# A change to a kernel

A Trainium2 kernel in raw Bass. Each change is traced through the code before it is run; then its result is given, and at the end why.

## The inputs

From the reference program:

~~~python
kernel_name = 'mk_prb_d1_jaxref_r8_0ee447'
~~~

The reference program's inputs, by name, type and shape:

~~~text
L0_attn_hidden_states: float32 [8, 256, 512]
L0_attn_Wq: float32 [4096, 512]
L0_attn_bq: float32 [4096]
L0_attn_Wk: float32 [1024, 512]
L0_attn_bk: float32 [1024]
L0_attn_Wv: float32 [1024, 512]
L0_attn_bv: float32 [1024]
L0_attn_Wo: float32 [512, 4096]
L0_attn_M: float32 [8, 128, 128]
L0_attn_z: float32 [8, 128]
L0_ffn_w: int8 [512, 512]
L0_ffn_w_scale: float32 [512, 512]
L0_ffn_b: float32 [512]
~~~

## The kernel

This version passes the check below. Parts that the changes do not touch are left out, as marked.

~~~python
from contextlib import ExitStack
import concourse.bass as bass
from concourse import mybir
F32 = mybir.dt.float32
F32R = mybir.dt.float32r
I8 = mybir.dt.int8
I32 = mybir.dt.int32
ALU = mybir.AluOpType
ACT = mybir.ActivationFunctionType
AX = mybir.AxisListType
LN_EPS = 1e-5
DEN_EPS = 1e-6
def retrieval_and_dense(nc, x_d, Wq_d, bq_d, Wo_d, M_d, z_d, w_d, wscale_d, b_d, out_d):
    P = 128
    HID = x_d.shape[-1]
    G, D, _ = M_d.shape
    R = Wq_d.shape[0] // (G * D)
    K = HID // P
    E = G * D
    HALF = E // 2
    GH = G // 2
    NC = HID // P
    xr = x_d.rearrange("b s c -> (b s) c")
    T = xr.shape[0] // P
    AHEAD = 4
    LAG = 2
    SLOTS = 5
    PAIRS = (T - 2 - AHEAD) // 2
    EARLY = T - 2 * SLOTS
    assert P == D and HID == 512 and HALF == 512 and R == 4 and T == 16 and AHEAD < EARLY
# ... lines 31 to 33 left out
    bq_g = bq_d.rearrange("(g r d) -> g r d", r=R, d=D)[:, 0, :]
    with ExitStack() as ctx:
# ... lines 36 to 41 left out
        x = sb("x", [P, T, HID])
        xn = sb("xn", [P, HID])
        xT_hi = sb("xT_hi", [P, 2, K, P], F32R)
        xT_lo = sb("xT_lo", [P, 2, K, P], F32R)
        WqT_hi = sb("WqT_hi", [P, K, E], F32R)
        WqT_lo = sb("WqT_lo", [P, K, E], F32R)
        wd_hi = sb("wd_hi", [P, K, HID], F32R)
        wd_lo = sb("wd_lo", [P, K, HID], F32R)
        P_hi = sb("P_hi", [P, G, HID], F32R)
        P_lo = sb("P_lo", [P, G, HID], F32R)
        bq_b = sb("bq_b", [P, G, D])
        z_b = sb("z_b", [P, G, D])
        b_b = sb("b_b", [P, HID])
# ... lines 55 to 57 left out
        aT_hi = sb("aT_hi", [P, 2, G, P], F32R)
        aT_lo = sb("aT_lo", [P, 2, G, P], F32R)
        Wo_sum = sb("Wo_sum", [P, 2, G, D])
        WoT = sb("WoT", [P, 2, G, P])
        MT = sb("MT", [P, G, D])
        w_words = sb("w_words", [P, K, HID // 4], I32)
        w_i8 = w_words[:].bitcast(I8)
        ident = sb("ident", [P, P])
# ... lines 66 to 70 left out
        den = sb("den", [P, G])
        den_e = sb("den_e", [P, G])
        rden = sb("rden", [P, G])
        def stage(slot):
            return x[:, EARLY + 2 * slot:EARLY + 2 * slot + 2, :].rearrange("p t c -> p (t c)")
        wscale = a[:, 0:2, :].rearrange("p s (k n) -> p (s k) n", n=HID)
        M_sb = a[:, 3, :].rearrange("p (g e) -> p g e", g=G)
        def a_slot(t, parity):
            return 2 + parity if isinstance(t, int) and t < LAG else parity
        xT_ps = bank("xT_ps")
        q_ps = [bank("q0_ps"), bank("q1_ps")]
        dense_ps = bank("dense_ps")
        aT_ps = [bank("aT0_ps"), bank("aT1_ps")]
        spare_ps = bank("spare_ps")
        attn_ps = bank("attn_ps")
        setup_ps = [aT_ps[0], aT_ps[1], spare_ps, attn_ps]
        x_in = [sem(f"x_in{t}") for t in range(EARLY)]
        x_rest_in = sem("x_rest_in")
        stage_in = [sem(f"stage_in{s}") for s in range(SLOTS)]
        w_in, wscale_in, bq_in, z_in, b_in, M_in = (
            sem(n) for n in ("w_in", "wscale_in", "bq_in", "z_in", "b_in", "M_in"))
# ... lines 92 to 99 left out
        xT_lo_ready = sem("xT_lo_ready")
        setup_filled = sem("setup_filled")
        setup_copied = sem("setup_copied")
        setup_lo_ready = sem("setup_lo_ready")
        wd_ready = sem("wd_ready")
        wd_hi_ready = sem("wd_hi_ready")
        wd_lo_ready = sem("wd_lo_ready")
# ... lines 107 to 110 left out
        q_filled = sem("q_filled")
# ... lines 112 to 119 left out
        a_ready = sem("a_ready")
        xb_ready = sem("xb_ready")
        dense_filled = sem("dense_filled")
        dense_added = sem("dense_added")
        aT_filled = sem("aT_filled")
        aT_hi_ready = sem("aT_hi_ready")
        aT_lo_ready = sem("aT_lo_ready")
        attn_filled = sem("attn_filled")
        attn_added = sem("attn_added")
        stored = sem("stored")
        block = ctx.enter_context(nc.Block())
        WQ_USES = 2 * K
        M_USE = WQ_USES
# ... lines 133 to 138 stand in the diff
            return lo_uses_before(u + 1) > lo_uses_before(u)
        def from_tile(t, n):
            return t >= n if isinstance(t, int) else True
        def tile(t):
            return x[:, bass.ds(t, 1), :].rearrange("p a c -> p (a c)")
        def wait_x(eng, t, parity):
            if isinstance(t, int) and t < EARLY:
                eng.wait_ge(x_in[t], 16)
            else:
                eng.wait_ge(x_rest_in, 8 * (t - parity) - 8 * EARLY + 16)
        @block.sync
        def _(sp):
            def load_x(t):
                sp.dma_start(x[:, t, :], x_t[t]).then_inc(x_in[t], 16)
            def load_wq(i):
                sp.dma_start(stage(i).rearrange("p (g c) -> p g c", g=2),
                             wq_t[:, 2 * i:2 * i + 2, 0, :]).then_inc(stage_in[i], 16)
            def load_wo(k):
                n = k + 4
                c, q = k // 4, k % 4
                if n - SLOTS >= 4:
                    old = n - SLOTS - 4
                    sp.wait_ge(pool_summed if old % 2 == 0 else dve_summed, old // 2 + 1)
                elif n >= SLOTS:
                    sp.wait_ge(setup_filled, ((n - SLOTS) // 2 + 1) * K)
                sp.dma_start(stage(n % SLOTS),
# ... lines 165 to 184 stand in the diff
            for s in range(SLOTS):
                last = 4 * NC - SLOTS + s
                slot = (last + 4) % SLOTS
                assert slot == s
                sp.wait_ge(pool_summed if last % 2 == 0 else dve_summed, last // 2 + 1)
                t = EARLY + 2 * s
                sp.dma_start(x[:, t:t + 2, :], x_t[t:t + 2].rearrange("t p c -> p t c")
                             ).then_inc(x_rest_in, 16)
                sp.wait_ge(x_rest_in, 16 * (s + 1))
            with sp.Fori(0, T) as t:
                sp.wait_ge(attn_added, t + 1)
                sp.dma_start(out_t[bass.ds(t, 1)].rearrange("t p c -> p (t c)"), tile(t)).then_inc(stored, 16)
            sp.wait_ge(stored, 16 * T)
        @block.gpsimd
        def _(pool):
            def rstd_of(t, parity):
                pool.wait_ge(vareps_ready, t + 1)
                if from_tile(t, 2):
                    pool.wait_ge(xn_ready, t - 1)
                nc.gpsimd.tensor_tensor(rstd[:, parity, :], vareps[:, parity, :], neg_half[:], ALU.pow
                                        ).then_inc(rstd_ready, 1)
            def add_b(t):
                if isinstance(t, int) and t == 0:
                    pool.wait_ge(b_in, 16)
                pool.wait_ge(xn_ready, t + 1)
                nc.gpsimd.tensor_tensor(tile(t), tile(t), b_b[:], ALU.add).then_inc(xb_ready, 1)
            def times_z(t, parity, h):
                cols = slice(h * HALF, (h + 1) * HALF)
                if isinstance(t, int) and t == 0 and h == 0:
                    pool.wait_ge(z_in, 16)
                pool.wait_ge(s_ready, 2 * t + h + 1)
                nc.gpsimd.tensor_tensor(ebuf[:, parity, cols], tbuf[:, parity, cols],
                                        z_b[:].rearrange("p g d -> p (g d)")[:, cols], ALU.mult
                                        ).then_inc(sz_ready, 1)
            def sum_wo(c):
                for q in (0, 2):
                    k = 4 * c + q
                    n = k + 4
                    v = stage(n % SLOTS).rearrange("p (g u v d) -> p g u v d", g=2, u=2, v=2)
                    if c >= 2 and q == 0:
                        pool.wait_ge(setup_filled, wo_use(c - 2) + 2)
                    pool.wait_ge(stage_in[n % SLOTS], 16 * (n // SLOTS + 1))
                    nc.gpsimd.tensor_tensor(v[:, :, :, 0, :], v[:, :, :, 0, :], v[:, :, :, 1, :], ALU.add
                                            ).then_inc(pool_pairs, 1)
                    pool.wait_ge(pool_pairs, k // 2 + 1)
                    nc.gpsimd.tensor_tensor(Wo_sum[:, c % 2, 2 * q:2 * q + 2, :], v[:, :, 0, 0, :],
                                            v[:, :, 1, 0, :], ALU.add).then_inc(pool_summed, 1)
            nc.gpsimd.memset(neg_half[:], -0.5).then_inc(consts_set, 1)
            nc.gpsimd.memset(ident[:], 0.0).then_inc(consts_set, 1)
            pool.wait_ge(consts_set, 2)
            nc.gpsimd.affine_select(out=ident[:], in_=ident[:], compare_op=ALU.not_equal, fill=1.0,
# ... lines 236 to 256 stand in the diff
                act.wait_ge(xT_filled, t + 1)
                if from_tile(t, 2):
                    act.wait_ge(dense_filled, t - 1)
                nc.scalar.activation(xT_hi[:, parity, :, :].rearrange("p k r -> p (k r)"), xT_ps[:], ACT.Copy
                                     ).then_inc(xT_hi_ready, 1)
            def exp_of(t, parity, h):
                cols = slice(h * HALF, (h + 1) * HALF)
                act.wait_ge(q_biased, 2 * t + h + 1)
                if from_tile(t, 2):
                    act.wait_ge(den_ready, t - 1)
                nc.scalar.activation(ebuf[:, parity, cols], tbuf[:, parity, cols], ACT.Relu, scale=-1.0
                                     ).then_inc(qneg_ready, 1)
                act.wait_ge(qneg_ready, 2 * t + h + 1)
                nc.scalar.activation(ebuf[:, parity, cols], ebuf[:, parity, cols], ACT.Exp, scale=-1.0
                                     ).then_inc(exp_ready, 1)
            def copy_aT_hi(t, parity, h):
                act.wait_ge(aT_filled, 2 * t + h + 1)
                if from_tile(t, 2):
                    act.wait_ge(attn_filled, t - 1)
                nc.scalar.activation(aT_hi[:, parity, h * GH:(h + 1) * GH, :].rearrange("p g r -> p (g r)"),
# ... lines 277 to 335 stand in the diff
                wait_x(dve, t, parity)
                nc.vector.bn_stats(stats[:], tile(t)).then_inc(stats_set, 1)
            def mean_and_variance(t, parity):
                nc.vector.bn_aggr(meanvar[:, parity, :], stats[:]).then_inc(meanvar_ready, 1)
            def variance_eps(t, parity):
                dve.wait_ge(meanvar_ready, t + 1)
                if from_tile(t, 2):
                    dve.wait_ge(rstd_ready, t - 1)
                nc.vector.tensor_scalar_add(vareps[:, parity, :], meanvar[:, parity, 1:2], LN_EPS
                                            ).then_inc(vareps_ready, 1)
            def normalise(t, parity):
                dve.wait_ge(rstd_ready, t + 1)
                if from_tile(t, 1):
                    dve.wait_ge(xT_filled, t)
                nc.vector.tensor_scalar(xn[:], tile(t), meanvar[:, parity, 0:1], rstd[:, parity, :],
                                        ALU.subtract, ALU.mult).then_inc(xn_ready, 1)
            def split_xT_lo(t, parity):
                dve.wait_ge(xT_hi_ready, t + 1)
                if from_tile(t, 2):
                    dve.wait_ge(dense_filled, t - 1)
                nc.vector.tensor_tensor(xT_lo[:, parity, :, :].rearrange("p k r -> p (k r)"), xT_ps[:],
                                        xT_hi[:, parity, :, :].rearrange("p k r -> p (k r)").bitcast(F32),
# ... lines 358 to 364 stand in the diff
                if isinstance(t, int) and t == 0 and h == 0:
                    dve.wait_ge(bq_in, 16)
                dve.wait_ge(q_filled, 2 * t + h + 1)
                nc.vector.tensor_tensor(tbuf[:, parity, cols], q_ps[h][:],
                                        bq_b[:].rearrange("p g d -> p (g d)")[:, cols], ALU.add
                                        ).then_inc(q_biased, 1)
            def make_s(t, parity, h):
                cols = slice(h * HALF, (h + 1) * HALF)
                dve.wait_ge(exp_ready, 2 * t + h + 1)
                nc.vector.scalar_tensor_tensor(tbuf[:, parity, cols], tbuf[:, parity, cols], 0.0,
                                               ebuf[:, parity, cols], ALU.max, ALU.add).then_inc(s_ready, 1)
            def denominator(t, parity):
                dve.wait_ge(sz_ready, 2 * t + 2)
                nc.vector.reduce_sum(den[:], ebuf[:, parity, :].rearrange("p (g d) -> p g d", g=G), AX.X
                                     ).then_inc(den_ready, 1)
                dve.wait_ge(den_ready, t + 1)
                nc.vector.tensor_scalar_add(den_e[:], den[:], DEN_EPS).then_inc(den_e_ready, 1)
                dve.wait_ge(den_e_ready, t + 1)
                nc.vector.reciprocal(rden[:], den_e[:]).then_inc(rden_ready, 1)
            def make_a(t, parity):
                if isinstance(t, int) and t == 1:
                    dve.wait_ge(setup_filled, M_USE + 2)
                if isinstance(t, int) and t in (2, 3):
                    dve.wait_ge(wd_hi_ready, 2)
                if from_tile(t, 4):
                    dve.wait_ge(aT_filled, 2 * t - 2)
                dve.wait_ge(rden_ready, t + 1)
                nc.vector.tensor_tensor(a[:, a_slot(t, parity), :].rearrange("p (g d) -> p g d", g=G),
                                        tbuf[:, parity, :].rearrange("p (g d) -> p g d", g=G),
                                        rden[:].unsqueeze(2).to_broadcast([P, G, D]), ALU.mult
                                        ).then_inc(a_ready, 1)
            def add_dense(t):
                dve.wait_ge(dense_filled, t + 1)
                dve.wait_ge(xb_ready, t + 1)
                nc.vector.tensor_tensor(tile(t), dense_ps[:], tile(t), ALU.add).then_inc(dense_added, 1)
            def split_aT_lo(t, parity, h):
                gs = slice(h * GH, (h + 1) * GH)
                dve.wait_ge(aT_hi_ready, 2 * t + h + 1)
                if from_tile(t, 2):
                    dve.wait_ge(attn_filled, t - 1)
                nc.vector.tensor_tensor(aT_lo[:, parity, gs, :].rearrange("p g r -> p (g r)"), aT_ps[h][:],
                                        aT_hi[:, parity, gs, :].rearrange("p g r -> p (g r)").bitcast(F32),
                                        ALU.subtract).then_inc(aT_lo_ready, 1)
            def add_attn(t):
                dve.wait_ge(attn_filled, t + 1)
                dve.wait_ge(dense_added, t + 1)
                nc.vector.tensor_tensor(tile(t), attn_ps[:], tile(t), ALU.add).then_inc(attn_added, 1)
            def sum_wo(c):
                for q in (1, 3):
                    k = 4 * c + q
                    n = k + 4
                    v = stage(n % SLOTS).rearrange("p (g u v d) -> p g u v d", g=2, u=2, v=2)
                    if c >= 2 and q == 1:
                        dve.wait_ge(setup_filled, wo_use(c - 2) + 2)
                    dve.wait_ge(stage_in[n % SLOTS], 16 * (n // SLOTS + 1))
                    nc.vector.tensor_tensor(v[:, :, :, 0, :], v[:, :, :, 0, :], v[:, :, :, 1, :], ALU.add
                                            ).then_inc(dve_pairs, 1)
                    dve.wait_ge(dve_pairs, k // 2 + 1)
                    nc.vector.tensor_tensor(Wo_sum[:, c % 2, 2 * q:2 * q + 2, :], v[:, :, 0, 0, :],
                                            v[:, :, 1, 0, :], ALU.add).then_inc(dve_summed, 1)
            def P_split(c):
# ... lines 426 to 451 stand in the diff
                add_bias(t, parity, 0)
                if stats_ahead:
                    mean_and_variance(t + 2, parity)
# ... lines 455 to 503 stand in the diff
                if isinstance(t, int) and t == 0:
                    pe.wait_ge(consts_set, 3)
                pe.wait_ge(xn_ready, t + 1)
                if from_tile(t, 1):
                    pe.wait_ge(xT_lo_ready, t)
# ... lines 509 to 539 stand in the diff
                    if from_tile(t, 1):
                        pe.wait_ge(aT_lo_ready, 2 * t - 1 + h)
                    for i in range(GH):
                        g = h * GH + i
                        last = nc.tensor.transpose(aT_ps[h][:, i * P:(i + 1) * P],
# ... lines 545 to 557 stand in the diff
                        pe.wait_ge(setup_copied, u - 3)
# ... lines 559 to 574 stand in the diff
                    transposes(M_USE + h, [M_sb[:, h * GH + i, :] for i in range(GH)])
            def transpose_wo(c):
                pe.wait_ge(pool_summed, 2 * c + 2)
                pe.wait_ge(dve_summed, 2 * c + 2)
                for h in range(2):
                    transposes(wo_use(c) + h, [Wo_sum[:, c % 2, h * GH + i, :] for i in range(GH)])
            def product_P(c):
                for h in range(2):
                    u = wo_use(c) + 2 + h
                    pe.wait_ge(setup_copied, wo_use(c) + h + 1)
# ... lines 585 to 631 stand in the diff
def kernel(**inputs):
    import numpy as np
    import concourse.bacc as bacc
    from concourse.bass_utils import run_bass_kernel_spmd
    nc = bacc.Bacc("TRN2", target_bir_lowering=False, num_devices=1)
    arrays, args = {}, []
    for name in _INS:
        v = np.ascontiguousarray(inputs[name])
        if v.dtype == np.int8:
            v = v.view(np.int32)
        arrays[f"in_{name}"] = v
        args.append(nc.dram_tensor(f"in_{name}", v.shape, mybir.dt.from_np(v.dtype), kind="ExternalInput").ap())
# ... lines 644 to 648 left out
~~~

## The check

Each version is built for the chip and then run in the instruction-level simulator with its race detector on. The run must end, and the outputs must be finite and agree with the reference within bounds. A version can fail by a data race, a semaphore race, a deadlock, NaN or inf, wrong values, a read of memory that it has not written, or a refusal by the build. The simulator fills memory that was never written with NaN and refuses most reads of bytes that still belong to an earlier tile.

## Change 1, to the kernel above

~~~diff
--- before.py
+++ after.py
@@ -133,6 +133,8 @@
         def wo_use(c):
             return M_USE + 2 + 4 * c
         USES = wo_use(NC)
+        def setup_bank(u):
+            return setup_ps[u % 4 if u < USES - 2 else u - USES + 4]
         def lo_uses_before(u):
             return sum(1 for v in range(u) if v < WQ_USES or (v >= wo_use(0) and (v - wo_use(0)) % 4 >= 2))
         def has_lo(u):
@@ -165,20 +167,22 @@
                              Wo_d[c * P:(c + 1) * P, q * 2 * R * D:(q + 1) * 2 * R * D]
                              ).then_inc(stage_in[n % SLOTS], 16)
             load_x(0)
-            for i in range(4):
-                load_wq(i)
+            load_wq(0)
+            load_wq(1)
             load_x(1)
+            load_wq(2)
+            load_wq(3)
+            sp.dma_start(bq_b[:], bq_g.unsqueeze(0).to_broadcast([P, G, D])).then_inc(bq_in, 16)
             sp.dma_start(w_words[:], w_d.rearrange("(k p) n -> p k n", p=P)).then_inc(w_in, 16)
             sp.dma_start(wscale, wscale_d.rearrange("(k p) n -> p k n", p=P)).then_inc(wscale_in, 16)
-            sp.dma_start(bq_b[:], bq_g.unsqueeze(0).to_broadcast([P, G, D])).then_inc(bq_in, 16)
             load_x(2)
             sp.dma_start(z_b[:], z_d.unsqueeze(0).to_broadcast([P, G, D])).then_inc(z_in, 16)
-            sp.dma_start(M_sb, M_d.rearrange("g d e -> d g e")).then_inc(M_in, 16)
             sp.dma_start(b_b[:], b_d.unsqueeze(0).to_broadcast([P, HID])).then_inc(b_in, 16)
             load_x(3)
+            sp.dma_start(M_sb, M_d.rearrange("g d e -> d g e")).then_inc(M_in, 16)
             for k in range(4 * NC):
                 load_wo(k)
-                if k == 5:
+                if k == 4:
                     load_x(4)
                 if k == 9:
                     load_x(5)
@@ -236,21 +240,30 @@
                                     base=0, pattern=[[-1, P]], channel_multiplier=1).then_inc(consts_set, 1)
             rstd_of(0, 0)
             rstd_of(1, 1)
-            def q_step(t, parity, stats_ahead=True):
-                if stats_ahead:
-                    rstd_of(t + 2, parity)
+            def s_times_z(t, parity):
+                for h in range(2):
+                    times_z(t, parity, h)
+            for t in range(2):
                 add_b(t)
-                for h in range(2):
-                    times_z(t, parity, h)
-            for t in range(AHEAD):
-                q_step(t, t % 2)
-                sum_wo(t)
+                s_times_z(t, t)
+                rstd_of(t + 2, t)
+            sum_wo(0)
+            for t in range(2, AHEAD):
+                rstd_of(t + 2, t % 2)
+                add_b(t)
+                sum_wo(2 * t - 3)
+                s_times_z(t, t % 2)
+                if t == 2:
+                    sum_wo(2)
             with pool.Fori(0, PAIRS) as i:
-                t = AHEAD + 2 * i
                 for j in range(2):
-                    q_step(t + j, j)
+                    t = AHEAD + 2 * i + j
+                    rstd_of(t + 2, j)
+                    add_b(t)
+                    s_times_z(t, j)
             for t in range(T - 2, T):
-                q_step(t, t % 2, stats_ahead=False)
+                add_b(t)
+                s_times_z(t, t % 2)
         @block.scalar
         def _(act):
             def copy_xT_hi(t, parity):
@@ -277,59 +290,67 @@
                                      aT_ps[h][:], ACT.Copy).then_inc(aT_hi_ready, 1)
             def copy_setup(u, out):
                 act.wait_ge(setup_filled, u + 1)
-                nc.scalar.activation(out, setup_ps[u % 4][:].rearrange("p (g c) -> p g c", g=4), ACT.Copy
+                nc.scalar.activation(out, setup_bank(u)[:].rearrange("p (g c) -> p g c", g=4), ACT.Copy
                                      ).then_inc(setup_copied, 1)
+            def exps_of(t, parity):
+                for h in range(2):
+                    exp_of(t, parity, h)
+            def copy_wd_hi():
+                for j in range(2):
+                    ks = slice(j * K // 2, (j + 1) * K // 2)
+                    act.wait_ge(wd_ready, j + 1)
+                    nc.scalar.activation(wd_hi[:, ks, :], wscale[:, ks, :], ACT.Copy).then_inc(wd_hi_ready, 1)
+            def copy_wo(c):
+                if c >= 2:
+                    act.wait_ge(setup_filled, wo_use(c - 2) + 4)
+                for h in range(2):
+                    copy_setup(wo_use(c) + h, WoT[:, c % 2, h * GH:(h + 1) * GH, :])
+            def copy_P_hi(c):
+                for h in range(2):
+                    copy_setup(wo_use(c) + 2 + h, P_hi[:, h * GH:(h + 1) * GH, c * P:(c + 1) * P])
+            def copy_a(t, parity):
+                for h in range(2):
+                    copy_aT_hi(t, parity, h)
             copy_xT_hi(0, 0)
             for u in range(WQ_USES):
                 h, k = u // K, u % K
                 copy_setup(u, WqT_hi[:, k, h * HALF:(h + 1) * HALF].rearrange("p (g c) -> p g c", g=4))
-            def q_step(t, parity, next_x=True):
-                if next_x:
-                    copy_xT_hi(t + 1, 1 - parity)
-                for h in range(2):
-                    exp_of(t, parity, h)
-            for t in range(AHEAD):
-                copy_xT_hi(t + 1, (t + 1) % 2)
-                if t == 0:
-                    for j in range(2):
-                        ks = slice(j * K // 2, (j + 1) * K // 2)
-                        act.wait_ge(wd_ready, j + 1)
-                        nc.scalar.activation(wd_hi[:, ks, :], wscale[:, ks, :], ACT.Copy).then_inc(wd_hi_ready, 1)
-                exp_of(t, t % 2, 0)
-                if t > 0:
-                    c = t - 1
-                    if c >= 2:
-                        act.wait_ge(setup_filled, wo_use(c - 2) + 4)
-                    for h in range(2):
-                        copy_setup(wo_use(c) + h, WoT[:, c % 2, h * GH:(h + 1) * GH, :])
-                exp_of(t, t % 2, 1)
-                if t == 0:
-                    for h in range(2):
-                        copy_setup(M_USE + h, MT[:, h * GH:(h + 1) * GH, :])
-                else:
-                    for h in range(2):
-                        copy_setup(wo_use(c) + 2 + h, P_hi[:, h * GH:(h + 1) * GH, c * P:(c + 1) * P])
-            c = NC - 1
-            act.wait_ge(setup_filled, wo_use(c - 2) + 4)
+            copy_xT_hi(1, 1)
+            exps_of(0, 0)
+            copy_wd_hi()
+            exps_of(1, 1)
             for h in range(2):
-                copy_setup(wo_use(c) + h, WoT[:, c % 2, h * GH:(h + 1) * GH, :])
-            for h in range(2):
-                copy_setup(wo_use(c) + 2 + h, P_hi[:, h * GH:(h + 1) * GH, c * P:(c + 1) * P])
-            def o_step(t, parity):
-                for h in range(2):
-                    copy_aT_hi(t, parity, h)
-            for t in range(LAG):
-                o_step(t, t % 2)
+                copy_setup(M_USE + h, MT[:, h * GH:(h + 1) * GH, :])
+            copy_xT_hi(2, 0)
+            copy_xT_hi(3, 1)
+            exp_of(2, 0, 0)
+            copy_wo(0)
+            exp_of(2, 0, 1)
+            copy_P_hi(0)
+            copy_xT_hi(4, 0)
+            exp_of(3, 1, 0)
+            copy_wo(1)
+            exp_of(3, 1, 1)
+            copy_P_hi(1)
+            copy_wo(2)
+            copy_P_hi(2)
+            copy_wo(3)
+            copy_a(0, 0)
+            copy_P_hi(3)
+            copy_a(1, 1)
+            copy_a(2, 0)
             with act.Fori(0, PAIRS) as i:
-                t = AHEAD + 2 * i
                 for j in range(2):
-                    o_step(t + j - LAG, j)
-                    q_step(t + j, j)
+                    t = AHEAD + 2 * i + j
+                    copy_xT_hi(t + 1, 1 - j)
+                    exps_of(t, j)
+                    copy_a(t - 1, 1 - j)
             for t in range(T - 2, T):
-                o_step(t - LAG, t % 2)
-                q_step(t, t % 2, next_x=t + 1 < T)
-            for t in range(T - LAG, T):
-                o_step(t, t % 2)
+                if t + 1 < T:
+                    copy_xT_hi(t + 1, (t + 1) % 2)
+                exps_of(t, t % 2)
+                copy_a(t - 1, (t - 1) % 2)
+            copy_a(T - 1, (T - 1) % 2)
         @block.vector
         def _(dve):
             def statistics(t, parity):
@@ -358,7 +379,7 @@
                                         ALU.subtract).then_inc(xT_lo_ready, 1)
             def setup_lo(u, out, hi):
                 dve.wait_ge(setup_copied, u + 1)
-                nc.vector.tensor_tensor(out, setup_ps[u % 4][:].rearrange("p (g c) -> p g c", g=4),
+                nc.vector.tensor_tensor(out, setup_bank(u)[:].rearrange("p (g c) -> p g c", g=4),
                                         hi.bitcast(F32), ALU.subtract).then_inc(setup_lo_ready, 1)
             def add_bias(t, parity, h):
                 cols = slice(h * HALF, (h + 1) * HALF)
@@ -426,26 +447,36 @@
                 for h in range(2):
                     gs, ns = slice(h * GH, (h + 1) * GH), slice(c * P, (c + 1) * P)
                     setup_lo(wo_use(c) + 2 + h, P_lo[:, gs, ns], P_hi[:, gs, ns])
-            for t in range(2):
-                statistics(t, t)
+            def statistics_at_once(t):
+                statistics(t, t % 2)
                 dve.wait_ge(stats_set, t + 1)
-                mean_and_variance(t, t)
-                variance_eps(t, t)
-            normalise(0, 0)
-            split_xT_lo(0, 0)
-            normalise(1, 1)
-            for u in range(WQ_USES):
+                mean_and_variance(t, t % 2)
+                variance_eps(t, t % 2)
+            def split_wq_lo(u):
                 h, k = u // K, u % K
                 cs = slice(h * HALF, (h + 1) * HALF)
                 setup_lo(u, WqT_lo[:, k, cs].rearrange("p (g c) -> p g c", g=4),
                          WqT_hi[:, k, cs].rearrange("p (g c) -> p g c", g=4))
-            dve.wait_ge(w_in, 16)
-            dve.wait_ge(wscale_in, 16)
-            for j in range(2):
-                ks = slice(j * K // 2, (j + 1) * K // 2)
-                nc.vector.tensor_tensor(wscale[:, ks, :], w_i8[:, ks, :], wscale[:, ks, :], ALU.mult
-                                        ).then_inc(wd_ready, 1)
-            def q_step(t, parity, stats_ahead=True, next_x=True):
+            def scale_w():
+                dve.wait_ge(w_in, 16)
+                dve.wait_ge(wscale_in, 16)
+                for j in range(2):
+                    ks = slice(j * K // 2, (j + 1) * K // 2)
+                    nc.vector.tensor_tensor(wscale[:, ks, :], w_i8[:, ks, :], wscale[:, ks, :], ALU.mult
+                                            ).then_inc(wd_ready, 1)
+            def split_wd_lo():
+                for j in range(2):
+                    ks = slice(j * K // 2, (j + 1) * K // 2)
+                    dve.wait_ge(wd_hi_ready, j + 1)
+                    nc.vector.tensor_tensor(wd_lo[:, ks, :], wscale[:, ks, :], wd_hi[:, ks, :].bitcast(F32),
+                                            ALU.subtract).then_inc(wd_lo_ready, 1)
+            def make_s_both(t, parity):
+                for h in range(2):
+                    make_s(t, parity, h)
+            def split_a(t, parity):
+                for h in range(2):
+                    split_aT_lo(t, parity, h)
+            def q_step(t, parity, stats_ahead=True, next_x=True, wo_chunk=None):
                 if stats_ahead:
                     statistics(t + 2, parity)
                     dve.wait_ge(stats_set, t + 3)
@@ -455,49 +486,74 @@
                     variance_eps(t + 2, parity)
                 if next_x:
                     split_xT_lo(t + 1, 1 - parity)
-                if isinstance(t, int) and t == 0:
-                    for j in range(2):
-                        ks = slice(j * K // 2, (j + 1) * K // 2)
-                        dve.wait_ge(wd_hi_ready, j + 1)
-                        nc.vector.tensor_tensor(wd_lo[:, ks, :], wscale[:, ks, :], wd_hi[:, ks, :].bitcast(F32),
-                                                ALU.subtract).then_inc(wd_lo_ready, 1)
-                if from_tile(t, 1):
-                    denominator(t - 1, 1 - parity)
+                denominator(t - 1, 1 - parity)
                 add_bias(t, parity, 1)
-                if from_tile(t, 1):
-                    make_a(t - 1, 1 - parity)
+                make_a(t - 1, 1 - parity)
                 if stats_ahead:
                     normalise(t + 2, parity)
-                for h in range(2):
-                    make_s(t, parity, h)
+                make_s_both(t, parity)
+                if wo_chunk is not None:
+                    sum_wo(wo_chunk)
+                    if wo_chunk == 3:
+                        P_split(1)
                 add_dense(t)
-            def o_start(t, parity):
-                for h in range(2):
-                    split_aT_lo(t, parity, h)
-            for t in range(AHEAD):
-                q_step(t, t % 2)
-                sum_wo(t)
-                if t > 0:
-                    P_split(t - 1)
-            P_split(NC - 1)
-            for t in range(LAG):
-                o_start(t, t % 2)
-                add_attn(t)
+            statistics_at_once(0)
+            normalise(0, 0)
+            split_xT_lo(0, 0)
+            for u in range(K):
+                split_wq_lo(u)
+            statistics_at_once(1)
+            for u in range(K, K + 2):
+                split_wq_lo(u)
+            normalise(1, 1)
+            for u in range(K + 2, WQ_USES):
+                split_wq_lo(u)
+            add_bias(0, 0, 0)
+            split_xT_lo(1, 1)
+            add_bias(0, 0, 1)
+            make_s_both(0, 0)
+            scale_w()
+            statistics_at_once(2)
+            add_bias(1, 1, 0)
+            split_wd_lo()
+            add_bias(1, 1, 1)
+            normalise(2, 0)
+            make_s_both(1, 1)
+            denominator(0, 0)
+            make_a(0, 0)
+            add_dense(0)
+            split_xT_lo(2, 0)
+            statistics_at_once(3)
+            add_dense(1)
+            normalise(3, 1)
+            sum_wo(0)
+            q_step(2, 0, wo_chunk=1)
+            sum_wo(2)
+            P_split(0)
+            q_step(3, 1, wo_chunk=3)
+            P_split(2)
+            split_a(0, 0)
+            P_split(3)
+            split_a(1, 1)
+            add_attn(0)
+            split_a(2, 0)
+            add_attn(1)
             with dve.Fori(0, PAIRS) as i:
-                t = AHEAD + 2 * i
                 for j in range(2):
-                    o_start(t + j - LAG, j)
-                    q_step(t + j, j)
-                    add_attn(t + j - LAG)
+                    t = AHEAD + 2 * i + j
+                    q_step(t, j)
+                    split_a(t - 1, 1 - j)
+                    add_attn(t - 2)
             for t in range(T - 2, T):
-                o_start(t - LAG, t % 2)
                 q_step(t, t % 2, stats_ahead=False, next_x=t + 1 < T)
-                add_attn(t - LAG)
-            denominator(T - 1, (T - 1) % 2)
-            make_a(T - 1, (T - 1) % 2)
-            for t in range(T - LAG, T):
-                o_start(t, t % 2)
-                add_attn(t)
+                split_a(t - 1, (t - 1) % 2)
+                if t == T - 1:
+                    denominator(t, t % 2)
+                    make_a(t, t % 2)
+                add_attn(t - 2)
+            split_a(T - 1, (T - 1) % 2)
+            add_attn(T - 2)
+            add_attn(T - 1)
         @block.tensor
         def _(pe):
             def transpose_x(t):
@@ -509,31 +565,30 @@
                 for k in range(K):
                     last = nc.tensor.transpose(xT_ps[:, k * P:(k + 1) * P], xn[:, k * P:(k + 1) * P], ident[:])
                 last.then_inc(xT_filled, 1)
-            def three_passes(out, xs, ws):
-                n = len(xs)
-                for i, ((x_hi, x_lo), (w_hi, w_lo)) in enumerate(zip(xs, ws)):
-                    nc.tensor.matmul(out, x_hi, w_hi, start=(i == 0), stop=False)
-                    nc.tensor.matmul(out, x_hi, w_lo, start=False, stop=False)
-                    last = nc.tensor.matmul(out, x_lo, w_hi, start=False, stop=(i == n - 1))
-                return last
-            def xT_parts(parity):
-                return [(xT_hi[:, parity, k, :], xT_lo[:, parity, k, :]) for k in range(K)]
+            def three_passes(out, x_hi, x_lo, w_hi, w_lo, start, stop):
+                nc.tensor.matmul(out, x_hi, w_hi, start=start, stop=False)
+                nc.tensor.matmul(out, x_hi, w_lo, start=False, stop=False)
+                return nc.tensor.matmul(out, x_lo, w_hi, start=False, stop=stop)
+            def q_chunk(parity, h, k):
+                cols = slice(h * HALF, (h + 1) * HALF)
+                return three_passes(q_ps[h][:], xT_hi[:, parity, k, :], xT_lo[:, parity, k, :],
+                                    WqT_hi[:, k, cols], WqT_lo[:, k, cols], k == 0, k == K - 1)
             def product_q(t, parity, h):
-                cols = slice(h * HALF, (h + 1) * HALF)
                 pe.wait_ge(xT_lo_ready, t + 1)
-                if isinstance(t, int) and t == 0:
-                    pe.wait_ge(setup_lo_ready, (h + 1) * K)
                 if from_tile(t, 1):
                     pe.wait_ge(q_biased, 2 * t - 1 + h)
-                three_passes(q_ps[h][:], xT_parts(parity),
-                             [(WqT_hi[:, k, cols], WqT_lo[:, k, cols]) for k in range(K)]).then_inc(q_filled, 1)
+                for k in range(K):
+                    last = q_chunk(parity, h, k)
+                last.then_inc(q_filled, 1)
             def product_dense(t, parity):
                 if isinstance(t, int) and t == 0:
                     pe.wait_ge(wd_lo_ready, 2)
                 if from_tile(t, 1):
                     pe.wait_ge(dense_added, t)
-                three_passes(dense_ps[:], xT_parts(parity),
-                             [(wd_hi[:, k, :], wd_lo[:, k, :]) for k in range(K)]).then_inc(dense_filled, 1)
+                for k in range(K):
+                    last = three_passes(dense_ps[:], xT_hi[:, parity, k, :], xT_lo[:, parity, k, :],
+                                        wd_hi[:, k, :], wd_lo[:, k, :], k == 0, k == K - 1)
+                last.then_inc(dense_filled, 1)
             def transpose_a(t, parity):
                 pe.wait_ge(a_ready, t + 1)
                 for h in range(2):
@@ -545,13 +600,21 @@
                                                    a[:, a_slot(t, parity), g * D:(g + 1) * D], ident[:])
                     last.then_inc(aT_filled, 1)
             def product_attn(t, parity):
-                pe.wait_ge(aT_lo_ready, 2 * t + 2)
                 if from_tile(t, 1):
                     pe.wait_ge(attn_added, t)
-                three_passes(attn_ps[:], [(aT_hi[:, parity, g, :], aT_lo[:, parity, g, :]) for g in range(G)],
-                             [(P_hi[:, g, :], P_lo[:, g, :]) for g in range(G)]).then_inc(attn_filled, 1)
+                for g in range(G):
+                    if g % GH == 0:
+                        h = g // GH
+                        pe.wait_ge(aT_lo_ready, 2 * t + h + 1)
+                        if isinstance(t, int) and t == 0:
+                            pe.wait_ge(setup_lo_ready, lo_uses_before(USES) if h else lo_uses_before(USES) - 1)
+                    last = three_passes(attn_ps[:], aT_hi[:, parity, g, :], aT_lo[:, parity, g, :],
+                                        P_hi[:, g, :], P_lo[:, g, :], g == 0, g == G - 1)
+                last.then_inc(attn_filled, 1)
             def setup_free(u):
-                if u >= 4:
+                if u >= USES - 2:
+                    pe.wait_ge(setup_copied, u - 1)
+                elif u >= 4:
                     if has_lo(u - 4):
                         pe.wait_ge(setup_lo_ready, lo_uses_before(u - 4) + 1)
                     else:
@@ -559,16 +622,15 @@
             def transposes(u, blocks):
                 setup_free(u)
                 for i, block_in in enumerate(blocks):
-                    last = nc.tensor.transpose(setup_ps[u % 4][:, i * P:(i + 1) * P], block_in, ident[:])
+                    last = nc.tensor.transpose(setup_bank(u)[:, i * P:(i + 1) * P], block_in, ident[:])
                 last.then_inc(setup_filled, 1)
-            def transpose_wq():
-                for u in range(WQ_USES):
-                    h, k = u // K, u % K
-                    if k == 0:
-                        for i in (2 * h, 2 * h + 1):
-                            pe.wait_ge(stage_in[i], 16)
-                    transposes(u, [stage(2 * h + i // 2)[:, (i % 2) * HID + k * P:(i % 2) * HID + (k + 1) * P]
-                                   for i in range(GH)])
+            def transpose_wq(u):
+                h, k = u // K, u % K
+                if k == 0:
+                    for i in (2 * h, 2 * h + 1):
+                        pe.wait_ge(stage_in[i], 16)
+                transposes(u, [stage(2 * h + i // 2)[:, (i % 2) * HID + k * P:(i % 2) * HID + (k + 1) * P]
+                               for i in range(GH)])
             def transpose_m():
                 pe.wait_ge(M_in, 16)
                 for h in range(2):
@@ -585,47 +647,69 @@
                     setup_free(u)
                     for i in range(GH):
                         g = h * GH + i
-                        last = nc.tensor.matmul(setup_ps[u % 4][:, i * P:(i + 1) * P], MT[:, g, :],
+                        last = nc.tensor.matmul(setup_bank(u)[:, i * P:(i + 1) * P], MT[:, g, :],
                                                 WoT[:, c % 2, g, :], start=True, stop=True)
                     last.then_inc(setup_filled, 1)
             transpose_x(0)
-            transpose_wq()
-            for t in range(AHEAD):
-                product_q(t, t % 2, 0)
-                transpose_x(t + 1)
-                product_q(t, t % 2, 1)
-                if t > 0:
-                    transpose_wo(t - 1)
-                product_dense(t, t % 2)
-                if t == 0:
-                    transpose_m()
-                else:
-                    product_P(t - 1)
-            transpose_wo(NC - 1)
-            product_P(NC - 1)
-            pe.wait_ge(setup_lo_ready, lo_uses_before(USES))
-            for t in range(LAG):
-                transpose_a(t, t % 2)
-                product_attn(t, t % 2)
+            for k in range(K):
+                transpose_wq(k)
+            pe.wait_ge(xT_lo_ready, 1)
+            for h in range(2):
+                for k in range(K):
+                    pe.wait_ge(setup_lo_ready, h * K + k + 1)
+                    last = q_chunk(0, h, k)
+                    if h == 0:
+                        if k == K - 1:
+                            last.then_inc(q_filled, 1)
+                        transpose_wq(K + k)
+            last.then_inc(q_filled, 1)
+            transpose_x(1)
+            for h in range(2):
+                product_q(1, 1, h)
+            product_dense(0, 0)
+            transpose_m()
+            transpose_x(2)
+            product_dense(1, 1)
+            product_q(2, 0, 0)
+            transpose_x(3)
+            product_q(2, 0, 1)
+            transpose_wo(0)
+            product_dense(2, 0)
+            product_P(0)
+            product_q(3, 1, 0)
+            transpose_x(4)
+            transpose_wo(1)
+            product_q(3, 1, 1)
+            product_P(1)
+            transpose_wo(2)
+            product_dense(3, 1)
+            product_P(2)
+            transpose_wo(3)
+            transpose_a(0, 0)
+            product_P(3)
+            transpose_a(1, 1)
+            product_attn(0, 0)
+            transpose_a(2, 0)
+            product_attn(1, 1)
             with pe.Fori(0, PAIRS) as i:
-                t = AHEAD + 2 * i
                 for j in range(2):
-                    transpose_a(t + j - LAG, j)
-                    product_q(t + j, j, 0)
-                    transpose_x(t + j + 1)
-                    product_q(t + j, j, 1)
-                    product_dense(t + j, j)
-                    product_attn(t + j - LAG, j)
+                    t = AHEAD + 2 * i + j
+                    product_q(t, j, 0)
+                    transpose_x(t + 1)
+                    product_q(t, j, 1)
+                    product_dense(t, j)
+                    transpose_a(t - 1, 1 - j)
+                    product_attn(t - 2, j)
             for t in range(T - 2, T):
-                transpose_a(t - LAG, t % 2)
                 product_q(t, t % 2, 0)
                 if t + 1 < T:
                     transpose_x(t + 1)
                 product_q(t, t % 2, 1)
                 product_dense(t, t % 2)
-                product_attn(t - LAG, t % 2)
-            for t in range(T - LAG, T):
-                transpose_a(t, t % 2)
+                transpose_a(t - 1, (t - 1) % 2)
+                product_attn(t - 2, t % 2)
+            transpose_a(T - 1, (T - 1) % 2)
+            for t in range(T - 2, T):
                 product_attn(t, t % 2)
 _INS = ["L0_attn_hidden_states", "L0_attn_Wq", "L0_attn_bq", "L0_attn_Wo", "L0_attn_M", "L0_attn_z",
         "L0_ffn_w", "L0_ffn_w_scale", "L0_ffn_b"]
~~~

### Trace

1. The hunks in the diff's order.
   - Helper: new `setup_bank(u)` sends the last two setup uses to other PSUM banks.
   - SP: reorders the loads of x, Wq, bq, w, wscale, M and b. `load_x(4)` moves to after k == 4.
   - Pool: reorders `rstd_of`, `add_b`, `times_z` and `sum_wo`.
   - ACT: `setup_bank`, a hand-written prologue, and a loop that now copies aT of t-1.
   - DVE: `setup_bank`, a hand-written prologue, `q_step` with `wo_chunk`, and `split_a(t - 1)`.
   - PE matmuls: `three_passes` per chunk, `product_attn` with setup_lo waits at t == 0, and a `setup_free` branch.
   - PE schedule: tile 0's q chunks interleave with the Wq transposes. `transpose_a(0, 0)` comes before `product_P(3)`, and the bare wait `pe.wait_ge(setup_lo_ready, lo_uses_before(USES))` is gone.

2. Numbers. K = 4, G = 8, NC = 4, WQ_USES = 8 and M_USE = 8. `wo_use(c)` = 10 + 4c gives 10, 14, 18, 22, so USES = 26. Uses with a lo pass are 0-7 and 12, 13, 16, 17, 20, 21, 24, 25, so `lo_uses_before(26)` = 16. The bank list is `[aT_ps[0], aT_ps[1], spare_ps, attn_ps]`. Uses 20 and 21 take banks 0 and 1; 22 and 23 take banks 2 and 3; 24 and 25 now take 24-26+4 = 2 and 3.

3. Do the loads deadlock against the new sum order? `load_wo(4)` has n = 8 and waits setup_filled >= 8, which the Wq transposes give, so x4 arrives before q_step(2) reads it. `load_wo(9)` has n = 13, old = 4, and waits pool_summed >= 3. Pool gives that in the first half of `sum_wo(1)`, after `rstd_of(4)` and `add_b(2)`, which need only x4 and xn(2). x5 then arrives for q_step(3). `load_wo(14)` has old = 9 and waits dve_summed >= 5, from `sum_wo(2)`, which DVE issues before q_step(3). No cycle.

4. Does tile 0's interleave close? The chunk at h = 0, k waits `setup_lo_ready` k+1, and `transpose_wq(4+k)` passes `setup_free` with that same count. DVE splits uses 0-3, then 4 and 5, `normalise(1, 1)` (xT_filled >= 1, given), then 6 and 7. The h = 1 chunks wait 5 to 8. WqT is fully split before q(1).

5. Is the wscale and M aliasing in `a` kept? a(0) goes to slot 2, which is free. a(1) goes to slot 3 and waits setup_filled >= 10, so M has been transposed. a(2) goes to slot 0 and waits wd_hi_ready >= 2; the wd_lo reads are earlier on DVE with completed counts that PE's dense product required before `add_dense(0)`. For a(3), made in the first loop trip (t = 4), the symbolic branch waits aT_filled >= 4; the wscale readers are already done. Closed.

6. Does the middle of the prologue run on? PE `product_P(0)` needs copies 11 and 12, which ACT makes between its two exps of tile 2. q_step(3) needs `transpose_x(4)`, issued before `transpose_wo(1)`. `product_P(1)` at u = 16 waits for lo of use 12, from `P_split(0)`, before q_step(3). `product_P(2)` at u = 20 waits for lo of use 16, from `P_split(1)` inside q_step(3). All of these advance.

7. Is P(3)'s new bank free? `setup_free(24)` waits setup_copied >= 23, so use 22 has left bank 2; `setup_free(25)` waits >= 24, so use 23 has left bank 3. Both were transposes with no lo pass. The remap is sound for its own two uses.

8. Are banks 0 and 1 free when `transpose_a(0, 0)` writes `aT_ps[0]` and `aT_ps[1]`? Their last tenants are uses 20 and 21 of `product_P(2)`. The readers are ACT `copy_P_hi(2)` (copy 20, then 21), then DVE `P_split(2)`, the lo counts 13 and 14. After filling use 21, PE waits as follows:
   - `transpose_wo(3)`: pool_summed >= 8 and dve_summed >= 8;
   - `setup_free(22)`: use 18 has no lo, so setup_copied >= 19;
   - `setup_free(23)`: setup_copied >= 20, meaning uses 0-19;
   - `transpose_a`: a_ready >= 1, given by `make_a(0, 0)` long before; the aT_lo wait is under `from_tile(t, 1)`, false for int 0.

   None covers copy 20, which would be count 21, nor any lo of use 20.

9. Could the sums cover it indirectly? DVE issues `sum_wo(3)` inside q_step(3), ahead of `P_split(1)` and `P_split(2)`. Pool's `sum_wo(3)` waits only setup_filled, stage_in and its own pair counts. Neither follows ACT's copy of use 20. The removed wait for lo count 16 stood before the first `transpose_a` and covered these accesses. The PE write to banks 0 and 1 is therefore unordered with ACT's reads and DVE's reads of P(2). The Trainium skill's PSUM page says that two engines on the same bank and quadrant at once raise a collision, and that the hardware does not arbitrate.

10. Is `attn_ps` free at `product_attn(0, 0)`? At g = 0 it waits aT_lo_ready >= 1 and `setup_lo_ready` >= 16-1 = 15. Count 15 is lo of use 24, in bank 2. Use 25 sits in bank 3, which is `attn_ps`, and its lo is count 16, awaited only at g = 4. The matmul with start at g = 0 writes the bank that DVE may still read for use 25. PE's earlier `transpose_a(1, 1)` waits aT_lo_ready 1 and 2, and `split_a(0, 0)` is issued before `P_split(3)`, so that gives nothing. This is a second unordered pair.

11. The steady loop: `transpose_a(t-1)` at t = 4 waits aT_lo_ready >= 5 and 6, given by `split_a(2, 0)`. `product_attn(t-2)` at t = 4 waits attn_added >= 2 and aT_lo_ready >= 5, then 6. At t = 15, q_step forms a(14), then `denominator(15)` and `make_a(15)` precede `add_attn(13)`. PE's last `transpose_a(15)` has its a_ready of 16. The tail closes.

12. Weighing: no deadlock is found, and the new operands keep the kinds and memories of the old ones. The first fault met is step 8, where PE overwrites `aT_ps` banks with no wait on the readers of uses 20 and 21; step 10 follows. Slow sums may hide the overlap in time, but no semaphore orders the pair, so a race detector should report it before any value is compared. The forecast is a data race on PSUM.

Verdict before the run: it fails with a data race (chance of passing: 4 in 100).

### Result

The version failed with a data race.

~~~text
PsumBankConflict: PSUM bank conflict (core 0): Activation READ(aT0_ps) and the earlier PE WRITE(aT0_ps) both use PSUM bank 4, partitions 0-31, and nothing orders them: the earlier instruction is PE instruction #263 and engine Activation is only synchronized with PE instructions through #248.
Prior Instruction I-1361 :  PE Matmult out=[dt.float32@aT0_ps_set+256:[[512, 128], [1, 128]]] in=[dt.float32@ident_set:[[128, 128], [1, 128]], dt.float32@a_set+2304:[[4096, 128], [1, 128]]] start_tensor_calc=True stop_tensor_calc=True is_transpose=True tile_size=(128, 128) tile_position=(0, 0) 
Current Instruction I-390 : ACT Activation wait:S[setup_filled]>=21 out=[dt.float32r@P_hi_set+256:[[4096, 128], [512, 4], [1, 128]]] in=[dt.float32@aT0_ps_set:[[512, 128], [1, 512]], 0, 1, 0] func=ActivationFunctionType.Copy  update:S[setup_copied]++1
~~~

## Trying a fix

Steps 8 and 9 found this fault: the PE write to `aT0_ps` (PE #263) is `transpose_a(0, 0)`; the ACT read waiting `setup_filled` >= 21 is use 20. Counts 13 and 14 must gate that write. Step 10's sibling needs count 16 before `attn_ps`.

~~~diff
--- before.py
+++ after.py
@@ -608,5 +608,5 @@
                         pe.wait_ge(aT_lo_ready, 2 * t + h + 1)
                         if isinstance(t, int) and t == 0:
-                            pe.wait_ge(setup_lo_ready, lo_uses_before(USES) if h else lo_uses_before(USES) - 1)
+                            pe.wait_ge(setup_lo_ready, lo_uses_before(USES))
                     last = three_passes(attn_ps[:], aT_hi[:, parity, g, :], aT_lo[:, parity, g, :],
                                         P_hi[:, g, :], P_lo[:, g, :], g == 0, g == G - 1)
@@ -686,4 +686,5 @@
             product_P(2)
             transpose_wo(3)
+            pe.wait_ge(setup_lo_ready, lo_uses_before(wo_use(NC - 1)))
             transpose_a(0, 0)
             product_P(3)
~~~

`lo_uses_before(22)` is 14, so ACT's copies and DVE's reads of uses 20 and 21 finish before the transposes. Count 16 frees `attn_ps` before the first product. `P_split(2)` needs nothing from `transpose_a(0, 0)`, and `P_split(3)` needs nothing from `product_attn(0, 0)`, so neither wait closes a cycle. The remaining risk is another race in the long reordered prologue, hidden by this report; the printed waits show none. Chance of passing: 88 in 100.

The patched version passed the check.

The run confirms that both waits build, complete and pass together; the patched version was not run on a chip. The patch cures the fault. Count 14 before `transpose_a(0, 0)` is stricter than its h == 0 transposes need, since count 13 already frees `aT_ps[0]`; those of h == 1 need count 14. Count 16 at g = 0 takes back the change's early start of the first four group products, but the bank needs it, since use 25 is in `attn_ps`. No run tested either hunk alone, so the need for the count 16 at g = 0 rests on the code and not on a run.

## Why change 1 failed

The passing kernel had `pe.wait_ge(setup_lo_ready, lo_uses_before(USES))`, count 16, before the first `transpose_a` and `product_attn`. It covered the readers in every setup bank, and the change removed it.

The deciding rule comes from the Trainium skill's PSUM page: two engines on one bank and quadrant must be ordered. That page says the hardware does not arbitrate and colliding reads mostly return wrong data, and a late reader would also take transposed `a` values for P, so the result on a chip could be wrong too (not run).

The trace in hindsight. The cause was reached. Step 8 decided it: setup_copied is awaited to 20, while copying use 20 gives 21. One clause of step 3 is too narrow: `rstd_of(4)` waits for `vareps_ready` >= 5, which DVE gives in q_step(2) only after `add_bias(2, 0, 0)`, so it needs `product_q(2, 0, 0)` as well as x4 and xn(2); PE issues that product before `transpose_wo(0)`, so the finding of no cycle stands.

The result settles step 9: the sums gave no hidden order to ACT's copy. Step 10's second fault was never reported by a run, but the code bears it out: count 15 covers use 24, while use 25 in `attn_ps` gives 16. The patched version awaits 16 there before the first matmul.

To carry over. When a change removes a wait that covered several PSUM banks, or moves a write to a shared bank, list the bank's last tenant and every engine that reads it. For each reader, find a count that it gives on completion and that the writer awaits before its write, directly or through another engine's wait.
